# A change to a kernel

A Trainium2 kernel in raw Bass. Each change is traced through the code before it is run; then its result is given, and at the end why.

## The kernel

This version passes the check below. Parts that the changes do not touch are left out, as marked.

~~~python
from contextlib import ExitStack
import concourse.bass as bass
from concourse import mybir
F32 = mybir.dt.float32
F16 = mybir.dt.float16
I32 = mybir.dt.int32
BF16 = mybir.dt.bfloat16
ALU = mybir.AluOpType
ACT = mybir.ActivationFunctionType
AX_X = mybir.AxisListType.X
def gnn(nc, x, src, dst, edge_attr, edge_sh, Wq, Wang_k, Wlin_k, W1k, b1k, W2k, Wang_v, Wlin_v, W1v, b1v, W2v,
        Wdot, Wout, L_W1, L_b1, L_W2, L_b2, L_gamma, L_beta, out):
    N, D = x.shape
    E = src.shape[0]
    A = edge_attr.shape[1]
    HID = W1k.shape[1]
    DK = W2k.shape[1]
    HD = Wdot.shape[0]
    H = DK // HD
    L = L_W1.shape[0]
    P = 125
    NB = N // P
    T = E // P
    G = 4
    GE = G * P
    IT = E // (2 * GE)
    CH = 16
    CG = -(-E // (GE * CH))
    CE = CG * GE
    CHH = CH * H
    CUT = 4
    DP = CH * CUT
    DE = CE // CUT
    DF = E // DE
    BUF = 10000
    PIECES = [(0, 4), (4, 7), (7, 10), (10, 13)]
    NC = E // GE
    JA = 2
# ... lines 39 to 42 left out
    SA = NCA + NWA - 1
    RB = NC + NB - 1
    SB = -(-RB // 16) * 16
    SK = (8, 4)
    QA, QB = SA // SK[0], SB // SK[1]
    PW = NB * WA
    GW = 500 // WA
    NPAIR = SA // 2
# ... lines 51 to 53 left out
    IDX = [(2, 50), (50, 100), (100, 150), (150, NC)]
    TERMS = 6
# ... lines 56 to 58 left out
    BIG = -1.0e30
    V1 = D // H + 1
    W = H * V1
# ... lines 62 to 64 left out
    with ctx:
# ... lines 66 to 73 left out
        pens = dram("pens", (3, CH * CE + 8), BF16)
# ... lines 75 to 79 left out
        ident = sb("ident", [128, 128])
# ... lines 81 to 99 left out
        Wout_sb = sb("Wout_sb", [D, D])
        LW1 = sb("LW1", [D, L, D])
        LW2 = sb("LW2", [D, L, D])
        Lvec = sb("Lvec", [D, 4, L])
# ... lines 104 to 120 left out
        idx_src = sb("idx_src", [P, NC * G], I32)
# ... lines 122 to 150 left out
        not_first = mark_mem[:, 0:CE // 2].bitcast(BF16)
        not_last = bufP[:, 0:CE]
        dst_pair = bufR[0:DP, 7850:7850 + DE + 1].bitcast(I32)
        dst_ends = sb("dst_ends", [DP, 2], I32)
        dst_ends_f = sb("dst_ends_f", [DP, 2])
        pen_rows = bufP[0:DP, 0:3 * DE].rearrange("p (w e) -> p w e", w=3)
# ... lines 157 to 196 left out
        bank = [ctx.enter_context(nc.psum_tensor(f"bank{i}", [128, 512], F32)) for i in range(8)]
        turned = bank[1][0:TERMS * A, :].bitcast(BF16)[:, 0:2 * G * PW_T].rearrange("p (r e) -> p r e", r=2 * G)
        srcR, dstR, hiA, dlA, okA = (bufA[0:QA, k * SK[0] * GA:(k + 1) * SK[0] * GA].rearrange("s (k e) -> s k e", k=SK[0]) for k in range(5))
        dstRB = alpha_em[0:QB, 0:SK[1] * GE].rearrange("s (k e) -> s k e", k=SK[1])
        startB = [alpha_em[0:QA, 2000:2000 + NCA], alpha_em[0:QB, 2000 + NCA:2000 + NCA + NC]]
        junk = alpha_em[0:QA, 2600:2600 + NCA]
        deg0, deg1 = (alpha_em[0:100, 3000 + k * 1000:4000 + k * 1000] for k in range(2))
        s_ident0, s_ident, s_iota, s_identb = (sem(n) for n in ("s_ident0", "s_ident", "s_iota", "s_identb"))
        s_zero, s_weights, s_node_weights, s_x_loaded, s_first_dst = (sem(n) for n in ("s_zero", "s_weights", "s_node_weights", "s_x_loaded", "s_first_dst"))
        s_chain, s_pad = sem("s_chain"), sem("s_pad")
        s_start, s_startB, s_steps, s_rows = (sem(n) for n in ("s_start", "s_startB", "s_steps", "s_rows"))
        s_rowsF, s_tabT, s_tab, s_walk_st, s_walk = (sem(n) for n in ("s_rowsF", "s_tabT", "s_tab", "s_walk_st", "s_walk"))
        s_keepr, s_keepT, s_goal = (sem(n) for n in ("s_keepr", "s_keepT", "s_goal"))
        s_deg0, s_degrees, s_degT, s_flagT, s_flag = (sem(n) for n in ("s_deg0", "s_degrees", "s_degT", "s_flagT", "s_flag"))
        s_wangT, s_wang, s_wparts, s_wst = (sem(n) for n in ("s_wangT", "s_wang", "s_wparts", "s_wst"))
        s_xnT, s_xn, s_qT, s_qTc, s_qn, s_qnc, s_qst = (sem(n) for n in ("s_xnT", "s_xn", "s_qT", "s_qTc", "s_qn", "s_qnc", "s_qst"))
        s_attributes, s_x_rows, s_values_st, s_dl, s_q_now = ([sem(f"{n}{q}") for q in range(2)] for n in ("s_attributes", "s_x_rows", "s_values_st", "s_dl", "s_q_now"))
        s_idx_x, s_idx0, s_idx = sem("s_idx_x"), sem("s_idx0"), sem("s_idx")
# ... lines 215 to 218 left out
        s_gated, s_values, s_k, s_qk, s_alpha = (sem(n) for n in ("s_gated", "s_values", "s_k", "s_qk", "s_alpha"))
        s_cnt0, s_marked, s_counted, s_taken, s_narrowed, s_dropped = (sem(n) for n in ("s_cnt0", "s_marked", "s_counted", "s_taken", "s_narrowed", "s_dropped"))
        s_adj_st, s_adj_res_st = ([sem(f"{n}{k}") for k in range(2)] for n in ("s_adj_st", "s_adj_res_st"))
        s_afree = sem("s_afree")
        s_dpair0, s_dpair, s_pen_rows, s_pen_st, s_pen, s_not_first, s_not_last = (sem(n) for n in ("s_dpair0", "s_dpair", "s_pen_rows", "s_pen_st", "s_pen", "s_not_first", "s_not_last"))
# ... lines 224 to 242 left out
        def within(g):
            return not isinstance(g, int) or g < NC
# ... lines 245 to 248 left out
        def by_row(a):
            return a.rearrange("p (r k j h) -> p k j r h", r=CH, k=CG, j=G)
# ... lines 251 to 253 left out
        NGRP = len(NG)
        assert len(NA) == NGRP
        LG = [(l, d) for l in range(L) for d in range(NGRP)]
# ... lines 257 to 262 stand in the diff
                sp.dma_start(first_dst[:, :], dst.rearrange("(o c e) -> o c e", o=1, e=GA)[:, :, 0]).then_inc(s_first_dst, 16)
            sp.wait_ge(s_deg0, 1)
            sp.dma_start(deg0.bitcast(I32), dst.rearrange("(p e) -> p e", p=100)).then_inc(s_degrees, 16)
            sp.dma_start(deg1.bitcast(I32)[0:99, :], dst[256:256 + 99000].rearrange("(p e) -> p e", p=99)).then_inc(s_degrees, 16)
# ... lines 267 to 282 stand in the diff
                     (b1c[HID:, :], b1v.rearrange("(a b) -> a b", b=1)),
                     (Wang_sb[:, 0, :], Wang_k), (Wang_sb[:, 1, :], Wang_v)]
# ... lines 285 to 295 stand in the diff
                    for w, tab in enumerate((c_i[k], w_i[k])):
                        sp.dma_start(walk_dram[k, w, 0:SK[k] * q].rearrange("(k q) -> q k", k=SK[k]), tab[:, :]).then_inc(s_walk_st, 16)
                sp.wait_ge(s_walk_st, 64)
# ... lines 299 to 309 stand in the diff
            sp.wait_ge(s_pen_rows, 1)
            with nc.allow_non_contiguous_dma(reason="a single value behind the rows"):
                sp.dma_start(pens[:, 0:DP * DE].rearrange("w (p e) -> p w e", e=DE), pen_rows).then_inc(s_pen_st, 16)
                sp.dma_start(pens[0:1, DP * DE:DP * DE + 1], pen_rows[DP - 1:DP, 1, 0:1]).then_inc(s_pen_st, 16)
            sp.wait_ge(s_qnc, len(range(0, NB, 8)) + 1)
            sp.dma_start(q_table.rearrange("b p c -> p b c"), q_rows).then_inc(s_qst, 16)
            sp.wait_ge(s_dl_rows, 1)
            sp.dma_start(local_dst.rearrange("(k q) (j p) -> q k j p", k=SK[1], j=G), dl_rows).then_inc(s_dl_st, 16)
# ... lines 318 to 321 left out
            def one(view, i):
                return view[bass.ds(i, 1)] if not isinstance(i, int) else view[i:i + 1]
            def load_dl(i, q):
                sp.dma_start(dl[:, q, :], one(dl_v, i)[0, q].partition_broadcast(128)).then_inc(s_dl[q], 16)
# ... lines 326 to 346 left out
            def load_es(i, q):
                sp.dma_start(es[:, q, 0, :, :], one(ea_v, i)[0, q]).then_inc(s_attributes[q], 16)
                sp.dma_start(es[:, q, 1, :, :], one(sh_v, i)[0, q]).then_inc(s_attributes[q], 16)
            def store(i, q):
                sp.wait_ge(s_values, done(2 * i + q))
                sp.sem_inc(s_pad, 1)
                sp.dma_start(one(v_v, i)[0, q], vo_rows[:, q, :]).then_inc(s_values_st[q], 16)
# ... lines 354 to 361 left out
            sp.wait_ge(s_qst, 16)
            sp.wait_ge(s_pen_st, 32)
            for r in range(CH):
                sp.dma_start(pen[r * H:(r + 1) * H, :], pens[0, r * CE:r * CE + CE + 1].partition_broadcast(H)).then_inc(s_pen, 16)
# ... lines 366 to 386 left out
            def slot(i, q, pairs):
# ... lines 388 to 392 left out
                for m, k, seen in pairs:
# ... lines 394 to 410 left out
            for k in range(2):
                sp.wait_ge(s_adj_st[k], 16 * NPAIR + 16)
                sp.wait_ge(s_adj_res_st[k], 16)
            with sp.If(over_sp["reg"]):
                for k in range(2):
                    sp.wait_ge(s_adj_res_st[k], 16 * NPAIR + 16)
                sp.sem_inc(s_pad, 1)
            sp.sem_inc(s_afree, 1)
            with sp.Fori(IT, SB // 2 - 1) as i:
                for q in range(2):
                    next_block(q, 2 * i + q)
# ... lines 422 to 427 stand in the diff
                for u in range(0, NV, 2):
                    c = sp.value_load(walkB[0:1, 0, bass.ds(NV * i + u, 1)], min_val=0, max_val=NC - 1)
                    sp.wait_ge(s_weighted, NV * i + u + 1)
# ... lines 431 to 438 left out
            for n, (l, d) in enumerate(LG):
# ... lines 440 to 442 left out
                elif n == 0:
                    sp.wait_ge(s_summed, SB + 4)
# ... lines 445 to 450 left out
            for k, (g, m) in enumerate(NG):
# ... lines 452 to 456 left out
        def _(pool):
            pool.memset(ident[:, :], 0.0).then_inc(s_ident0, 1)
            pool.wait_ge(s_ident0, 1)
            pool.affine_select(out=ident[:, :], in_=ident[:, :], compare_op=ALU.not_equal, fill=1.0, base=0,
# ... lines 461 to 464 left out
            for k, q in enumerate((QA, QB)):
                pool.iota(step_i[k][:, :], pattern=[[q, SK[k]]], base=0, channel_multiplier=1).then_inc(s_iota, 1)
            pool.iota(chunk_i[:, :], pattern=[[1, NCA]], base=0, channel_multiplier=0).then_inc(s_iota, 1)
            pool.iota(dummy_i[:, :], pattern=[[0, SA // DUMMY], [1, DUMMY]], base=NWA, channel_multiplier=0).then_inc(s_iota, 1)
            pool.wait_ge(s_steps, 1)
            for rws, table, ci, n, e in ((dstRB, dst, c_i[1], SK[1], GE), (dstR, dst, c_i[0], SK[0], GA), (srcR, src, c_i[0], SK[0], GA)):
# ... lines 471 to 477 stand in the diff
                for j in range(G):
                    pool.indirect_dma_start(xg[:, q * G + j, :], None, x,
                                            bass.IndirectOffsetOnAxis(ap=idx_slot[:, q, j:j + 1], axis=0)).then_inc(s_x_rows[q], 16)
# ... lines 481 to 504 left out
            for g in range(NC - 4, NC - 2):
# ... lines 506 to 509 left out
            with pool.Fori(0, SB // NV) as i:
                for u in range(NV):
                    c = pool.value_load(walkB[0:1, 0, bass.ds(NV * i + u, 1)], min_val=0, max_val=NC - 1)
                    pool.wait_ge(s_product, NV * i + u + 1)
                    pool.wait_ge(s_values_ld[u], 16 * i + 16)
                    e = alpha_em[:, bass.ds(c * (G * H), G * H)].rearrange("p (j h) -> p j h", j=G)
                    pool.tensor_tensor(gs[:, u % 4, :, :].rearrange("p j (h v) -> p j h v", h=H),
                                       v_ring[0:P, u, :].rearrange("p (j h v) -> p j h v", j=G, h=H),
                                       e.unsqueeze(3).to_broadcast([P, G, H, V1]), ALU.mult).then_inc(s_weighted, 1)
        @block.scalar
# ... lines 520 to 525 stand in the diff
                act.wait_ge(s_xnT, k + 1)
                act.copy(fT[:, g * P:(g + m) * P], bank[k % 2][:, 0:m * P]).then_inc(s_xn, 1)
            for k, (g, m) in enumerate(NG):
                act.wait_ge(s_qT, k + 1)
                act.copy(h1T[0:DK, g * P:(g + m) * P], bank[2 + k % 2][0:DK, 0:m * P]).then_inc(s_qTc, 1)
            def index_x(i, q, g):
                act.wait_ge(s_turned, two_ago(g))
                act.copy(idx_slot[:, q, :], idx_src[:, bass.ds(g * G, G)]).then_inc(s_idx_x, 1)
            act.wait_ge(s_idx0, 16)
            index_x(0, 0, 0)
            index_x(0, 1, 1)
            def copies(g, q):
                act.wait_ge(s_turned, done(g))
                act.wait_ge(s_gated, two_ago(g))
                act.copy(xT[:, q, :], bank[0][:, 0:GE]).then_inc(s_xTc, 1)
# ... lines 541 to 551 left out
            def relu(g, q):
                act.wait_ge(s_hidden, done(g))
                act.wait_ge(s_edges, two_ago(g))
                act.activation(hidT[:, q, :], bank[1][:, 0:GE], ACT.Relu, bias=b1c[:, 0:1]).then_inc(s_hidc, 1)
# ... lines 556 to 582 left out
            def narrow(m, k, seen):
                act.wait_ge(s_taken, m + 3)
                act.wait_ge(s_adj_st[k], 32 * seen + 16)
                act.copy(cnt_bf[:, k, :, :], cnt[:, k, :, :]).then_inc(s_narrowed, 1)
            def slot(i, q, pairs):
# ... lines 588 to 595 left out
                for m, k, seen in pairs:
                    narrow(m, k, seen)
# ... lines 598 to 600 left out
                for m, k, seen in pairs:
# ... lines 602 to 609 left out
            act.wait_ge(s_idx, 16 * len(IDX))
# ... lines 611 to 626 left out
            for m, k, seen in one_pair(IT - 1, 1):
                narrow(m, k, seen)
                puts(m, k)
            for q in range(2):
# ... lines 631 to 639 stand in the diff
                         bank[1][:, 0:GE].rearrange("c (j p) -> c j p", j=G)).then_inc(s_ala, 1)
            def weights(a, b):
                for k in range(a, b):
                    if k % 2 == 1:
                        act.wait_ge(s_eT, k + 1)
                        act.copy(by_row(alpha_em)[:, k], bank[5][0:P, :].rearrange("p (j r h) -> p j r h", j=G, r=CH)).then_inc(s_eTa, 1)
            for n, (a, b) in enumerate(PIECES):
                act.wait_ge(s_sub, n + 1)
                act.activation(al[:, a * GE:b * GE], al[:, a * GE:b * GE], ACT.Exp).then_inc(s_exp, 1)
# ... lines 649 to 651 left out
            with act.Fori(0, SB // NV) as i:
                for u in range(1, NV, 2):
                    c = act.value_load(walkB[0:1, 0, bass.ds(NV * i + u, 1)], min_val=0, max_val=NC - 1)
# ... lines 655 to 660 left out
            for k, (g, m) in enumerate(NG):
                act.wait_ge(s_nfT, k + 1)
                act.copy(fT[:, g * P:(g + m) * P], bank[k % 2][:, 0:m * P]).then_inc(s_nfc, 1)
            def roots(n0):
                for k, (g, m) in enumerate(NG):
# ... lines 666 to 671 left out
            def split(n0, of, wait, also=None):
                for k in range(NGRP + 1):
                    if k < NGRP:
                        g, m = NG[k]
                        wait(k)
                        act.copy(parts[:, g:g + m, 0, :], of(k, g, m)).then_inc(s_high, 1)
# ... lines 678 to 685 left out
            for l in range(L):
                for k, (g, m) in enumerate(NG):
                    act.wait_ge(s_mlp1, l * NGRP + k + 1)
                    act.activation(h1T[:, g * P:(g + m) * P], bank[2 + k % 2][:, 0:m * P], ACT.Relu,
                                   bias=Lvec[:, 0, l:l + 1]).then_inc(s_mlp1c, 1)
                    act.wait_ge(s_mlp2, l * NGRP + k + 1)
                    act.activation(h2T[:, g * P:(g + m) * P], bank[4 + k % 2][:, 0:m * P], ACT.Relu,
                                   bias=Lvec[:, 1, l:l + 1]).then_inc(s_mlp2c, 1)
# ... lines 694 to 698 left out
        def _(pe):
# ... lines 700 to 707 left out
            pe.matmul(bank[4][0:QB, 0:NC], lhsT=ones[:, 0:QB], rhs=start_row[1][:, :], start=True, stop=True).then_inc(s_startB, 1)
            pe.wait_ge(s_degT, 1)
            pe.transpose(bank[6][0:1, 0:100], flag_col[:, :], ident[0:100, 0:100]).then_inc(s_flagT, 1)
            pe.wait_ge(s_weights, 16 * (11 + H))
            for w in range(2):
                mm = pe.transpose(bank[7][0:A, w * D:(w + 1) * D], Wang_sb[:, w, :], ident[:, :])
            mm.then_inc(s_wangT, 1)
            pe.wait_ge(s_x_loaded, 16)
            for k, (g, m) in enumerate(NG):
                if k >= 2:
                    pe.wait_ge(s_xn, k - 1)
                for b in range(m):
                    mm = pe.transpose(bank[k % 2][:, b * P:(b + 1) * P], x_nm[:, g + b, :], ident[0:P, 0:P])
                mm.then_inc(s_xnT, 1)
            for k, (g, m) in enumerate(NG):
# ... lines 723 to 728 left out
            for k, g in enumerate(range(0, NB, 8)):
                if k >= 1:
                    pe.wait_ge(s_qnc, k)
                for b in range(g, min(g + 8, NB)):
# ... lines 733 to 749 stand in the diff
            pe.wait_ge(s_keepr, 1)
            for h in range(2):
# ... lines 752 to 757 stand in the diff
                pe.wait_ge(s_xTc, one_ago(g))
                if not first:
                    pe.wait_ge(s_qk, g - 2)
# ... lines 761 to 765 left out
                for j in range(G):
                    mm = pe.transpose(bank[0][:, j * P:(j + 1) * P], xg[:, q * G + j, :], ident[0:P, 0:P])
                mm.then_inc(s_turned, 1)
            def features(q, g):
                pe.wait_ge(s_sTc, done(g))
                pe.wait_ge(s_gated, one_ago(g))
                for w in range(2):
                    pe.matmul(bank[2 + w][:, 0:GE], lhsT=W_st[:, 1 + w, :], rhs=sT[:, q, 1, :], start=True, stop=True)
                pe.wait_ge(s_hidc, one_ago(g))
                pe.matmul(bank[1][:, 0:GE], lhsT=W_st[:, 0, :], rhs=sT[:, q, 0, :], start=True, stop=True).then_inc(s_hidden, 1)
            def edges(q, g):
# ... lines 777 to 780 left out
                for j in range(G):
                    e = slice(j * P, (j + 1) * P)
                    pe.matmul(pair_bank(j // 2)[:, j % 2, 0:DK + D], lhsT=hidT[:, q, e], rhs=W2c[:, :], start=True, stop=True)
                    pe.matmul(pair_bank(j // 2)[:, j % 2, DK + D:], lhsT=yk[:, q, e], rhs=Wlk[:, :], start=True, stop=True)
                    mm = pe.matmul(bank[6][0:P, j * D:(j + 1) * D], lhsT=yv[:, q, e], rhs=Wlv[:, :], start=True, stop=True)
                mm.then_inc(s_edges, 1)
            def count(m, k):
                pe.wait_ge(s_marked, m + 1)
                pe.wait_ge(s_taken, m + 2)
                for t in range(2):
                    for j in range(JA):
                        mm = pe.matmul(bank[4][0:P, t * PW:(t + 1) * PW], lhsT=ohl[:, k, t, j, :], rhs=ohp[:, k, t, j, :],
                                       start=(j == 0), stop=(j == JA - 1))
                mm.then_inc(s_counted, 1)
            def q_edges(i, k, s, o=bank[0]):
                pe.wait_ge(s_ohT, done(s))
                pe.wait_ge(s_q_now[k], 16 * i + 16)
                for j in range(G):
                    for t in range(QP):
                        mm = pe.matmul(o[0:P, j * DK:(j + 1) * DK], lhsT=ohT[:, k, j * P:(j + 1) * P],
                                       rhs=q_now[0:P, k, t * DK:(t + 1) * DK], start=(t == 0), stop=(t == QP - 1))
                mm.then_inc(s_q_edges, 1)
            def slot(i, q, pairs):
                g = 2 * i + q
                if within(g + 1):
                    features(1 - q, g + 1)
                edges(q, g)
                m, k, seen = pairs[0]
# ... lines 809 to 821 stand in the diff
            for q in range(2):
                slot(0, q, two_pairs(q))
            with pe.Fori(1, TWO // 2) as i:
# ... lines 825 to 832 left out
            pe.wait_ge(s_hidc, done(NC - 1))
            with pe.Fori(IT, SB // 2) as i:
# ... lines 835 to 837 left out
            for k in range(CG):
# ... lines 839 to 841 left out
                for j in range(G):
                    mm = pe.transpose(bank[k % 2][:, j * P:(j + 1) * P], relaid[:, k, j].rearrange("p r h -> p (r h)"), ident[0:P, 0:P])
                mm.then_inc(s_alT, 1)
            pe.wait_ge(s_endsd, 1)
            for w in range(4):
                mm = pe.transpose(bank[2][0:1, w * CHH:(w + 1) * CHH], ends[:, w:w + 1], ident[:, :])
            mm.then_inc(s_endT, 1)
            pe.wait_ge(s_rowE, 1)
            for w in range(2):
                mm = pe.matmul(bank[3][:, w:w + 1], lhsT=row_c[:, w, :], rhs=ones[:, 0:1], start=True, stop=True)
            mm.then_inc(s_carT, 1)
            for n, (a, b) in enumerate(PIECES):
                pe.wait_ge(s_exp, n + 1)
                for k in range(a, b):
                    if k >= 2:
                        pe.wait_ge(s_eTa if k % 2 else s_eTc, k // 2)
                    for j in range(G):
                        mm = pe.transpose(bank[4 + k % 2][0:P, j * CHH:(j + 1) * CHH], al[:, k * GE + j:(k + 1) * GE:G], ident[:, :])
                    mm.then_inc(s_eT, 1)
            with pe.Fori(0, SB // 4) as i:
                for u in range(4):
# ... lines 863 to 866 left out
                    for j in range(G):
                        mm = pe.matmul(bank[u][0:P, 0:W], lhsT=oh[:, u, j, :], rhs=gs[:, u, j, :], start=(j == 0), stop=(j == G - 1))
                    mm.then_inc(s_product, 1)
            def out_rows(k):
# ... lines 871 to 874 left out
                for b in range(m):
                    mm = pe.matmul(bank[2 + k % 2][0:P, b * D:(b + 1) * D], lhsT=fT[:, (g + b) * P:(g + b + 1) * P], rhs=Wout_sb[:, :],
                                   start=True, stop=True)
                mm.then_inc(s_qn, 1)
            pe.wait_ge(s_node_weights, 16 * 7)
            for k, (g, m) in enumerate(NG):
# ... lines 881 to 883 left out
                for b in range(m):
                    mm = pe.transpose(bank[k % 2][:, b * P:(b + 1) * P], tmp[:, (g + b) * D:(g + b + 1) * D], ident[0:P, 0:P])
                mm.then_inc(s_nfT, 1)
# ... lines 887 to 891 left out
            def products(n, first, some=(0, NB)):
# ... lines 893 to 895 left out
                for b in range(*some):
                    for w in range(3):
                        mm = pe.matmul(o, lhsT=parts[:, b, w, :], rhs=cols[:, b], start=first and b == 0 and w == 0,
# ... lines 899 to 904 left out
            def mlp1(l, k):
# ... lines 906 to 909 left out
                pe.matmul(bank[2 + k % 2][:, 0:m * P], lhsT=LW1[:, l, :], rhs=fT[:, g * P:(g + m) * P], start=True, stop=True).then_inc(s_mlp1, 1)
            def mlp2(l, k):
# ... lines 912 to 915 left out
                pe.matmul(bank[4 + k % 2][:, 0:m * P], lhsT=LW2[:, l, :], rhs=h1T[:, g * P:(g + m) * P], start=True, stop=True).then_inc(s_mlp2, 1)
            def first_products(l, k):
# ... lines 918 to 924 left out
                mm = products(n, True, (g, g + m))
                if k == NGRP - 1:
                    mm.then_inc(s_main, 1)
            def x_turn(k):
# ... lines 929 to 932 left out
                for b in range(m):
                    mm = pe.transpose(bank[2 + k % 2][:, b * P:(b + 1) * P], x_nm[:, g + b, :], ident[0:P, 0:P])
                mm.then_inc(s_nfT, 1)
# ... lines 936 to 942 left out
            for l in range(L):
# ... lines 944 to 961 left out
                for k, (g, m) in enumerate(NG):
# ... lines 963 to 967 left out
                    for b in range(m):
                        mm = pe.transpose(bank[6 + k % 2][0:P, b * D:(b + 1) * D], fT[:, (g + b) * P:(g + b + 1) * P], ident[:, :])
                    mm.then_inc(s_backT, 1)
# ... lines 971 to 976 left out
        def _(dve):
            chain = [0]
            def link(ins):
                chain[0] += 1
                ins.then_inc(s_chain, 1)
                dve.wait_ge(s_chain, chain[0])
# ... lines 983 to 985 left out
            dve.sem_inc(s_taken, 2)
            dve.memset(dst_ends[:, :], -1)
            dve.memset(dst_pair, -1).then_inc(s_dpair0, 1)
# ... lines 989 to 1000 left out
            dve.wait_ge(s_first_dst, 16)
            C = 12582912.0
            def window(o, of, size, k):
                link(dve.tensor_scalar(o, of, (size - 1) / 2.0, 1.0 / size, ALU.subtract, ALU.mult))
                link(dve.tensor_scalar(o, o, C, None, ALU.add))
                link(dve.tensor_scalar(o, o, C, None, ALU.subtract))
            for k, (size, starts) in enumerate(((WA, first_dst[:, :]), (P, first_dst[:, 0:NCA:NCA // NC]))):
                window(start_row[k][:, :], starts, size, k)
                link(dve.tensor_tensor(start_row[k][:, :], start_row[k][:, :], chunk_i[:, 0:(NCA, NC)[k]], ALU.add))
# ... lines 1010 to 1012 left out
            link(dve.tensor_copy(startB[1], bank[4][0:QB, 0:NC]))
            for w, (q, size, last, n) in enumerate(((QA, WA, NWA + SA, NCA), (QB, P, NB - 1, NC))):
                link(dve.tensor_copy(step_f[w][:, :], step_i[w][:, :]))
                for k in range(SK[w]):
                    link(dve.tensor_scalar(junk[0:q, 1:n], startB[w][:, 1:n], step_f[w][:, k:k + 1], None, ALU.is_le))
                    link(dve.reduce_sum(c_f[w][:, k:k + 1], junk[0:q, 1:n], axis=AX_X))
                link(dve.tensor_tensor(w_f[w][:, :], step_f[w][:, :], c_f[w][:, :], ALU.subtract))
                link(dve.tensor_scalar(w_min[w][:, :], w_f[w][:, :], float(last), None, ALU.min))
                link(dve.tensor_scalar(wn_f[w][:, :], w_f[w][:, :], float(size), None, ALU.mult))
# ... lines 1022 to 1034 stand in the diff
            dve.sem_inc(s_degT, 1)
            dve.wait_ge(s_flagT, 1)
            link(dve.tensor_reduce(flag_f[:, 0:1], bank[6][0:1, 0:100], AX_X, ALU.max))
            link(dve.tensor_copy(flag_i[:, 0:1], flag_f[:, 0:1]))
            dve.sem_inc(s_flag, 1)
            dve.wait_ge(s_wang, 1)
            dve.wait_ge(s_weights, 16 * (11 + H))
# ... lines 1042 to 1047 left out
            dve.tensor_copy(ident_bf[:, :], ident[:, :]).then_inc(s_identb, 1)
            for k, g in enumerate(range(0, NB, 8)):
# ... lines 1050 to 1052 left out
            dve.wait_ge(s_qnc, len(range(0, NB, 8)))
            link(dve.memset(q_rows, 0.0))
            for t in range(QP):
                link(dve.tensor_copy(q_parts[:, :, t, :], qn))
# ... lines 1057 to 1062 stand in the diff
            link(dve.tensor_scalar(dl_rows, dstRB.rearrange("s k (p j) -> s k j p", j=G), -1.0, float(P), ALU.max, ALU.min))
            dve.sem_inc(s_dl_rows, 1)
            for k in range(SK[0]):
                link(dve.tensor_scalar(dlA[:, k, :], dstR[:, k, :].bitcast(I32), wn_f[0][:, k:k + 1], None, ALU.subtract))
            window(hiA, srcR.bitcast(I32), P, 0)
            link(dve.scalar_tensor_tensor(out=srcR, in0=hiA, scalar=-float(P), in1=srcR.bitcast(I32), op0=ALU.mult, op1=ALU.add))
            link(dve.tensor_scalar(okA, dlA, 0.0, None, ALU.is_ge))
            link(dve.scalar_tensor_tensor(out=okA, in0=dlA, scalar=float(WA), in1=okA, op0=ALU.is_lt, op1=ALU.mult))
            link(dve.scalar_tensor_tensor(out=dlA, in0=hiA, scalar=float(WA), in1=dlA, op0=ALU.mult, op1=ALU.add))
            link(dve.scalar_tensor_tensor(out=dlA, in0=dlA, scalar=1.0, in1=okA, op0=ALU.add, op1=ALU.mult))
            link(dve.tensor_scalar(dlA, dlA, 1.0, None, ALU.subtract))
# ... lines 1074 to 1083 stand in the diff
            dve.sem_inc(s_keepr, 1)
            link(dve.tensor_tensor(late_row[:, 0:SA - 1], walkA[:, 0:SA - 1], walkA[:, 1:SA], ALU.not_equal))
            link(dve.memset(late_row[:, SA - 1:SA], 1.0))
            link(dve.tensor_tensor(junk_row[:, :], walkA[:, :], dummy_i[:, :], ALU.subtract))
            link(dve.tensor_tensor(junk_row[:, :], junk_row[:, :], late_row[:, :], ALU.mult))
# ... lines 1089 to 1093 left out
            def gated(q, g):
# ... lines 1095 to 1097 left out
                dve.tensor_tensor(yk[:, q, :], xT[:, q, :], bank[2][:, 0:GE], ALU.mult)
                dve.tensor_tensor(yv[:, q, :], xT[:, q, :], bank[3][:, 0:GE], ALU.mult).then_inc(s_gated, 1)
            def keys(q, g, b):
                home = kt[:, bass.ds(g % RING, 1), 2 * b:2 * b + 2, :].rearrange("p o j k -> p (o j) k")
                dve.tensor_tensor(home, rad[:, q, 2 * b:2 * b + 2, 0:DK], pair_bank(b)[:, :, DK + D:], ALU.mult).then_inc(s_k, 1)
            def values(i, q):
                if not (isinstance(i, int) and i == 0):
                    dve.wait_ge(s_values_st[q], 16 * i)
                dve.tensor_tensor(vo[:, q, :, :].rearrange("p j (h v) -> p j h v", h=H)[:, :, :, 0:D // H],
                                  rad[:, q, :, DK:].rearrange("p j (h v) -> p j h v", h=H),
                                  bank[6][0:P, :].rearrange("p (j h v) -> p j h v", j=G, h=H), ALU.mult).then_inc(s_values, 1)
# ... lines 1109 to 1112 left out
            def chunk_of(s):
                return dve.value_load(walkB[0:1, 0, bass.ds(s, 1)], min_val=0, max_val=NC - 1)
            def scores(s, c, keys_made=None, of=bank[0]):
                dve.wait_ge(s_q_edges, done(s))
                dve.wait_ge(s_k, keys_made or 2 * s + 2)
                dve.tensor_tensor(qk[:, :, :], kt[:, bass.ds(c % RING, 1), :, :].rearrange("p o j k -> p (o j) k"),
                                  of[0:P, 0:G * DK].rearrange("p (j k) -> p j k", j=G), ALU.mult).then_inc(s_qk, 1)
                dve.wait_ge(s_qk, s + 1)
                dve.reduce_sum(part_alpha[:, :], qk[:, :, :].rearrange("p j (h k) -> p (j h) k", h=H), axis=AX_X).then_inc(s_reduced, 1)
            def add_scores(s, c):
                dve.wait_ge(s_reduced, s + 1)
                if not isinstance(s, int) or s >= 1:
                    dve.wait_ge(s_alpha, s)
                o = alpha_em[:, bass.ds(c * (G * H), G * H)]
                dve.tensor_tensor(o, o, part_alpha[:, :], ALU.add).then_inc(s_alpha, 1)
            def alpha(s, keys_made=None, of=bank[0]):
                c = chunk_of(s)
                scores(s, c, keys_made, of)
                add_scores(s, c)
            def mark(m, k):
                dve.wait_ge(s_counted, m + 1)
                for t in range(2):
                    for j in range(JA):
# ... lines 1136 to 1138 left out
            def take0(m, k):
                dve.wait_ge(s_counted, m + 3)
                dve.wait_ge(s_narrowed, m + 1)
                dve.wait_ge(s_taken, m + 2)
                dve.scalar_tensor_tensor(out=cnt[:, k, 0, :], in0=cnt[:, 1 - k, 1, :], scalar=keep[:, bass.ds(2 * m, 1)],
                                         in1=bank[4][0:P, 0:PW], op0=ALU.mult, op1=ALU.add).then_inc(s_half, 1)
            def take1(m, k):
                dve.wait_ge(s_half, m + 1)
                dve.scalar_tensor_tensor(out=cnt[:, k, 1, :], in0=cnt[:, k, 0, :], scalar=keep[:, bass.ds(2 * m + 1, 1)],
                                         in1=bank[4][0:P, PW:2 * PW], op0=ALU.mult, op1=ALU.add).then_inc(s_taken, 1)
            def drop(pairs):
                with dve.If(over):
                    for m, k, seen in pairs:
                        dve.wait_ge(s_narrowed, m + 3)
                        dve.wait_ge(s_taken, m + 3)
                        dve.wait_ge(s_adj_res_st[k], 32 * seen + 16)
# ... lines 1155 to 1159 left out
            dve.wait_ge(s_wst, 16 * TERMS)
# ... lines 1161 to 1163 left out
            dve.wait_ge(s_qst, 16)
# ... lines 1165 to 1169 left out
            def slot(i, q, pairs, before):
# ... lines 1171 to 1178 left out
                m, k, seen = pairs[0]
# ... lines 1180 to 1215 left out
            dve.wait_ge(s_alpha, SB)
# ... lines 1217 to 1219 left out
            dve.wait_ge(s_counted, NPAIR + 2)
            for a, b in PIECES:
                dve.tensor_copy(relaid[:, a:b].rearrange("p k j r h -> p (k j) r h"),
                                alpha_em.rearrange("p (r t h) -> p t r h", r=CH, h=H)[:, a * G:b * G]).then_inc(s_relaid, 1)
            for k in range(0, CG, 2):
                dve.wait_ge(s_alT, k + 1)
                dve.tensor_copy(al[:, k * GE:(k + 1) * GE].rearrange("c (p j) -> c j p", j=G),
                                bank[0][:, 0:GE].rearrange("c (j p) -> c j p", j=G)).then_inc(s_alc, 1)
            FIRST, LAST, INNER, LINK = range(4)
            dve.wait_ge(s_pen, 16 * CH)
# ... lines 1230 to 1236 left out
            dve.wait_ge(s_not_last, 16 * CH)
            dve.tensor_copy(ends[:, INNER:INNER + 1], not_last[:, 0:1])
            dve.tensor_copy(ends[:, LINK:LINK + 1], pen[:, CE:CE + 1]).then_inc(s_endsd, 1)
# ... lines 1240 to 1254 left out
            dve.wait_ge(s_not_first, 16 * CH)
# ... lines 1256 to 1262 left out
            def weights(a, b):
                for k in range(a, b):
                    if k % 2 == 0:
                        dve.wait_ge(s_eT, k + 1)
                        dve.tensor_copy(by_row(alpha_em)[:, k], bank[4][0:P, :].rearrange("p (j r h) -> p j r h", j=G, r=CH)).then_inc(s_eTc, 1)
# ... lines 1268 to 1423 left out
~~~

## The check

Each version is built for the chip and then run in the instruction-level simulator with its race detector on. The run must end, and the outputs must be finite and agree with the reference within bounds. A version can fail by a data race, a semaphore race, a deadlock, NaN or inf, wrong values, a read of memory that it has not written, or a refusal by the build. The simulator fills memory that was never written with NaN and refuses most reads of bytes that still belong to an earlier tile.

## Change 1, to the kernel above

~~~diff
--- before.py
+++ after.py
@@ -257,6 +257,8 @@
         def back_rows(k, g, m):
             return bank[6 + k % 2][0:P, 0:m * D].rearrange("p (b f) -> p b f", b=m)
         block = ctx.enter_context(nc.Block())
+        src_v = src.rearrange("(g p j) -> p g j", p=P, j=G)
+        rows_of = idx_src.rearrange("p (g j) -> p g j", j=G)
         @block.sync
         def _(sp):
             with nc.allow_non_contiguous_dma(reason="one value for each chunk"):
@@ -267,16 +269,6 @@
             sp.dma_start(deg1.bitcast(I32)[99:100, 0:E - 99256], dst[99256:E].rearrange("(p e) -> p e", p=1)).then_inc(s_degrees, 16)
             sp.dma_start(x_nm[:, :, :], x.rearrange("(b p) f -> p b f", p=P)).then_inc(s_x_loaded, 16)
             sp.wait_ge(s_zero, 1)
-            sp.wait_ge(s_dpair0, 1)
-            parts_of_rows = dst[0:DF * DE].rearrange("(p e) -> p e", e=DE)
-            whole_rows = dst[0:E // CE * CE].rearrange("(r e) -> r e", e=CE)
-            with nc.allow_non_contiguous_dma(reason="one value for each part of a row"):
-                sp.dma_start(dst_pair[0:DF, 1:DE + 1], parts_of_rows).then_inc(s_dpair, 16)
-                sp.dma_start(dst_pair[DF:DF + 1, 1:1 + E - DF * DE], dst[DF * DE:E].rearrange("(p e) -> p e", p=1)).then_inc(s_dpair, 16)
-                sp.dma_start(dst_pair[1:DF + 1, 0:1], parts_of_rows[:, DE - 1:DE]).then_inc(s_dpair, 16)
-                for u in range(CUT):
-                    sp.dma_start(dst_ends[u:DP - CUT:CUT, :], whole_rows[:, 0:CE:CE - 1]).then_inc(s_dpair, 16)
-                sp.dma_start(dst_ends[DP - CUT:DP, 0:1], dst[E // CE * CE:E // CE * CE + 1].partition_broadcast(CUT)).then_inc(s_dpair, 16)
             loads = [(Wq_sb[:, :], Wq), (Wlk[:, :], Wlin_k), (Wlv[:, :], Wlin_v),
                      (W_src[:, 0, 0:HID], W1k), (W_src[:, 0, HID:], W1v), (W2c[0:HID, 0:DK], W2k), (W2c[HID:, DK:], W2v),
                      (b1c[0:HID, :], b1k.rearrange("(a b) -> a b", b=1)),
@@ -285,11 +277,13 @@
             loads += [(Wdot_bd[h * HD:(h + 1) * HD, h * HD:(h + 1) * HD], Wdot) for h in range(H)]
             for a, b in loads:
                 sp.dma_start(a, b).then_inc(s_weights, 16)
-            src_v = src.rearrange("(g p j) -> p g j", p=P, j=G)
-            rows_of = idx_src.rearrange("p (g j) -> p g j", j=G)
-            sp.dma_start(rows_of[:, 0:2, :], src_v[:, 0:2, :]).then_inc(s_idx0, 16)
-            for a, b in IDX:
-                sp.dma_start(rows_of[:, a:b, :], src_v[:, a:b, :]).then_inc(s_idx, 16)
+            sp.wait_ge(s_dpair0, 1)
+            parts_of_rows = dst[0:DF * DE].rearrange("(p e) -> p e", e=DE)
+            whole_rows = dst[0:E // CE * CE].rearrange("(r e) -> r e", e=CE)
+            with nc.allow_non_contiguous_dma(reason="one value for each part of a row"):
+                sp.dma_start(dst_pair[0:DF, 1:DE + 1], parts_of_rows).then_inc(s_dpair, 16)
+                sp.dma_start(dst_pair[DF:DF + 1, 1:1 + E - DF * DE], dst[DF * DE:E].rearrange("(p e) -> p e", p=1)).then_inc(s_dpair, 16)
+                sp.dma_start(dst_pair[1:DF + 1, 0:1], parts_of_rows[:, DE - 1:DE]).then_inc(s_dpair, 16)
             sp.wait_ge(s_steps, 1)
             with nc.allow_non_contiguous_dma(reason="two numbers for each step"):
                 for k, q in enumerate((QA, QB)):
@@ -299,11 +293,8 @@
                 sp.dma_start(walkA[:, :], walk_dram[0, 1:2, :]).then_inc(s_walk, 16)
                 sp.dma_start(walkB[:, 0, :], walk_dram[1, 0:1, 0:SB]).then_inc(s_walk, 16)
                 sp.dma_start(walkB[:, 1, :], walk_dram[1, 1:2, 0:SB]).then_inc(s_walk, 16)
-                sp.dma_start(Wout_sb[:, :], Wout).then_inc(s_node_weights, 16)
-                sp.dma_start(LW1[:, :, :], L_W1.rearrange("l a b -> a l b")).then_inc(s_node_weights, 16)
-                sp.dma_start(LW2[:, :, :], L_W2.rearrange("l a b -> a l b")).then_inc(s_node_weights, 16)
-                for k, vec in enumerate((L_b1, L_b2, L_gamma, L_beta)):
-                    sp.dma_start(Lvec[:, k, :], vec.rearrange("l a -> a l")).then_inc(s_node_weights, 16)
+            for a, b in IDX[1:]:
+                sp.dma_start(rows_of[:, a:b, :], src_v[:, a:b, :]).then_inc(s_idx, 16)
             sp.wait_ge(s_wparts, 1)
             for t in range(TERMS):
                 sp.dma_start(W_st[t * A:(t + 1) * A, :, :], W_parts[:, W_PART[t], :, :]).then_inc(s_wst, 16)
@@ -422,6 +413,16 @@
                     next_row(i, q, 2 * i + q)
             sp.wait_ge(s_q_edges, one_ago(SB - 2))
             load_q(SB - 1, 1)
+            sp.wait_ge(s_taken, NPAIR + 2)
+            sp.wait_ge(s_alpha, SB - 1)
+            for r in range(CH):
+                sp.dma_start(not_first[r * H:(r + 1) * H, :], pens[1, r * CE:(r + 1) * CE].partition_broadcast(H)).then_inc(s_not_first, 16)
+            sp.dma_start(Wout_sb[:, :], Wout).then_inc(s_node_weights, 16)
+            sp.dma_start(LW1[:, :, :], L_W1.rearrange("l a b -> a l b")).then_inc(s_node_weights, 16)
+            sp.dma_start(LW2[:, :, :], L_W2.rearrange("l a b -> a l b")).then_inc(s_node_weights, 16)
+            with nc.allow_non_contiguous_dma(reason="a column for each layer"):
+                for k, vec in enumerate((L_b1, L_b2, L_gamma, L_beta)):
+                    sp.dma_start(Lvec[:, k, :], vec.rearrange("l a -> a l")).then_inc(s_node_weights, 16)
             over = over_sp["reg"]
             sp.wait_ge(s_sub, len(PIECES))
             with sp.Fori(0, SB // NV) as i:
@@ -471,7 +472,6 @@
                 for k in range(n):
                     pool.indirect_dma_start(rws[:, k, :].bitcast(I32), None, table.rearrange("(c e) -> c e", e=e),
                                             bass.IndirectOffsetOnAxis(ap=ci[:, k:k + 1], axis=0)).then_inc(s_rows, 16)
-            pool.wait_ge(s_qst, 16)
             def gather_x(q, g):
                 pool.wait_ge(s_idx_x, g + 1)
                 pool.sem_inc(s_pad, 1)
@@ -520,6 +520,14 @@
         def _(act):
             for s in (s_sTc, s_xTc, s_hidc, s_radc):
                 act.sem_inc(s, 2)
+            act.wait_ge(s_first_dst, 16)
+            act.dma_start(rows_of[:, 0:2, :], src_v[:, 0:2, :]).then_inc(s_idx0, 16)
+            act.dma_start(rows_of[:, IDX[0][0]:IDX[0][1], :], src_v[:, IDX[0][0]:IDX[0][1], :]).then_inc(s_idx, 16)
+            whole_rows = dst[0:E // CE * CE].rearrange("(r e) -> r e", e=CE)
+            with nc.allow_non_contiguous_dma(reason="one value for each part of a row"):
+                for u in range(CUT):
+                    act.dma_start(dst_ends[u:DP - CUT:CUT, :], whole_rows[:, 0:CE:CE - 1]).then_inc(s_dpair, 16)
+                act.dma_start(dst_ends[DP - CUT:DP, 0:1], dst[E // CE * CE:E // CE * CE + 1].partition_broadcast(CUT)).then_inc(s_dpair, 16)
             act.wait_ge(s_wangT, 1)
             act.copy(W_src[:, 1:3, :], bank[7][0:A, 0:2 * D].rearrange("p (w f) -> p w f", w=2)).then_inc(s_wang, 1)
             for k, (g, m) in enumerate(NG):
@@ -631,9 +639,9 @@
                 act.wait_ge(s_values_st[q], 16 * IT)
             act.wait_ge(s_turned, done(NC - 1))
             act.wait_ge(s_taken, NPAIR + 2)
-            for tile, w, landed in ((not_last, 2, s_not_last), (not_first, 1, s_not_first)):
-                for r in range(CH):
-                    act.dma_start(tile[r * H:(r + 1) * H, :], pens[w, r * CE:(r + 1) * CE].partition_broadcast(H)).then_inc(landed, 16)
+            for r in range(CH):
+                act.wait_ge(s_alpha, NC + r + 1)
+                act.dma_start(not_last[r * H:(r + 1) * H, :], pens[2, r * CE:(r + 1) * CE].partition_broadcast(H)).then_inc(s_not_last, 16)
             for k in range(1, CG, 2):
                 act.wait_ge(s_alT, k + 1)
                 act.copy(al[:, k * GE:(k + 1) * GE].rearrange("c (p j) -> c j p", j=G),
@@ -733,17 +741,17 @@
                     mm = pe.matmul(bank[4][0:P, (b - g) * DK:(b - g + 1) * DK], lhsT=h1T[0:DK, b * P:(b + 1) * P],
                                    rhs=Wdot_bd[:, :], start=True, stop=True)
                 mm.then_inc(s_qn, 1)
-            pe.wait_ge(s_wst, 16 * TERMS)
-            pe.wait_ge(s_identb, 1)
             n = 0
             for tab, q, js in ((dlA, QA, JA), (srcR, QA, JA), (dstRB, QB, G)):
                 pe.wait_ge(s_rowsF, 1 if q == QA else 2)
-                for k in range(SK[q == QB]):
+                for k in range(0, SK[q == QB], 2):
                     if n >= 2:
                         pe.wait_ge(s_tab, n - 1)
-                    for j in range(js):
-                        edges_j = slice(j * P, (j + 1) * P) if js == JA else slice(j, GE, G)
-                        mm = pe.transpose(bank[6 + n % 2][0:P, j * q:(j + 1) * q], tab[:, k, edges_j], ident[0:q, 0:q])
+                    for t in range(2):
+                        for j in range(js):
+                            edges_j = slice(j * P, (j + 1) * P) if js == JA else slice(j, GE, G)
+                            at = (t * js + j) * q
+                            mm = pe.transpose(bank[6 + n % 2][0:P, at:at + q], tab[:, k + t, edges_j], ident[0:q, 0:q])
                     mm.then_inc(s_tabT, 1)
                     n += 1
             pe.wait_ge(s_tab, n)
@@ -752,6 +760,8 @@
                 mm = pe.matmul(bank[6 + h][0:P, 0:SA // 2], lhsT=ones[:, 0:P], rhs=keep_row[:, h * (SA // 2):(h + 1) * (SA // 2)], start=True, stop=True)
             mm.then_inc(s_keepT, 1)
             pe.wait_ge(s_goal, 1)
+            pe.wait_ge(s_wst, 16 * TERMS)
+            pe.wait_ge(s_identb, 1)
             def turn(i, q, g, first=False):
                 pe.wait_ge(s_x_rows[q], 16 * G * i + 16 * G)
                 pe.wait_ge(s_part3, g + 1)
@@ -809,13 +819,13 @@
                 count(m, k)
                 if within(g + 2):
                     turn(i + 1, q, g + 2, isinstance(g, int) and g == 0)
-                for m, k, seen in pairs[1:]:
-                    count(m, k)
                 if within(g + 2):
                     pe.wait_ge(s_xTc, done(g + 2))
                 else:
                     pe.wait_ge(s_qk, g)
                 q_edges(i, q, g)
+                for m, k, seen in pairs[1:]:
+                    count(m, k)
             turn(0, 0, 0, True)
             features(0, 0)
             turn(0, 1, 1, True)
@@ -1022,13 +1032,6 @@
                 link(dve.tensor_copy(c_i[w][:, :], c_f[w][:, :]))
                 link(dve.tensor_copy(w_i[w][:, :], w_min[w][:, :]))
             dve.sem_inc(s_steps, 1)
-            dve.wait_ge(s_dpair, 16 * (4 + CUT))
-            link(dve.tensor_copy(dst_ends_f[:, :], dst_ends[:, :]))
-            dve.tensor_tensor(pen_rows[:, 0, :], dst_pair[:, 1:DE + 1], dst_pair[:, 0:DE], ALU.not_equal)
-            for w in range(2):
-                link(dve.tensor_scalar(pen_rows[:, 1 + w, :], dst_pair[:, 1:DE + 1], dst_ends_f[:, w:w + 1], BIG, ALU.not_equal, ALU.mult))
-            link(dve.tensor_scalar(pen_rows[:, 0, :], pen_rows[:, 0, :], BIG, None, ALU.mult))
-            dve.sem_inc(s_pen_rows, 1)
             dve.wait_ge(s_degrees, 48)
             link(dve.tensor_tensor(deg0, deg0.bitcast(I32), deg1.bitcast(I32), ALU.is_equal))
             link(dve.tensor_reduce(flag_col[:, :], deg0, AX_X, ALU.max))
@@ -1057,6 +1060,13 @@
                 if t < QP - 1:
                     link(dve.tensor_tensor(qn, qn, q_parts[:, :, t, :], ALU.subtract))
             dve.sem_inc(s_qnc, 1)
+            dve.wait_ge(s_dpair, 16 * (4 + CUT))
+            link(dve.tensor_copy(dst_ends_f[:, :], dst_ends[:, :]))
+            dve.tensor_tensor(pen_rows[:, 0, :], dst_pair[:, 1:DE + 1], dst_pair[:, 0:DE], ALU.not_equal)
+            for w in range(2):
+                link(dve.tensor_scalar(pen_rows[:, 1 + w, :], dst_pair[:, 1:DE + 1], dst_ends_f[:, w:w + 1], BIG, ALU.not_equal, ALU.mult))
+            link(dve.tensor_scalar(pen_rows[:, 0, :], pen_rows[:, 0, :], BIG, None, ALU.mult))
+            dve.sem_inc(s_pen_rows, 1)
             dve.wait_ge(s_rows, 16 * (2 * SK[0] + SK[1]))
             for k in range(SK[1]):
                 link(dve.tensor_scalar(dstRB[:, k, :], dstRB[:, k, :].bitcast(I32), wn_f[1][:, k:k + 1], None, ALU.subtract))
@@ -1074,10 +1084,10 @@
             dve.sem_inc(s_rowsF, 2)
             n = 0
             for tab, q, js in ((pairA, QA, JA), (loA, QA, JA), (dstB, QB, G)):
-                for k in range(SK[q == QB]):
+                for k in range(0, SK[q == QB], 2):
                     dve.wait_ge(s_tabT, n + 1)
-                    dve.tensor_copy(tab[:, k * q:(k + 1) * q, :].rearrange("p s j -> p j s"),
-                                    bank[6 + n % 2][0:P, 0:js * q].rearrange("p (j s) -> p j s", j=js)).then_inc(s_tab, 1)
+                    dve.tensor_copy(tab[:, k * q:(k + 2) * q, :].rearrange("p (t s) j -> p t j s", t=2),
+                                    bank[6 + n % 2][0:P, 0:2 * js * q].rearrange("p (t j s) -> p t j s", t=2, j=js)).then_inc(s_tab, 1)
                     n += 1
             dve.wait_ge(s_walk, 48)
             link(dve.tensor_tensor(keep_row[:, 1:SA], walkA[:, 1:SA], walkA[:, 0:SA - 1], ALU.is_equal))
~~~

### Trace

1. The hunks, in order.
 - Hunk 1: `src_v` and `rows_of` move to block level.
 - Hunk 2: SP loses the early `dst_pair`/`dst_ends` loads and the `dst_ends` loads altogether.
 - Hunk 3: SP loads `dst_pair` after the weights; the `s_idx0` load and the first `s_idx` piece leave SP.
 - Hunk 4: node weights leave this spot, and `IDX[1:]` is loaded here.
 - Hunk 5: SP loads `not_first` and the node weights after the step loop.
 - Hunk 6: Pool loses `wait_ge(s_qst, 16)`.
 - Hunk 7: ACT, at its start, loads `idx_src` pieces and `dst_ends`, after `s_first_dst`.
 - Hunk 8: ACT loads `not_last` row by row behind `s_alpha`.
 - Hunks 9 and 13: table transposes go two k at a time through banks 6 and 7.
 - Hunk 10: PE's `s_wst`/`s_identb` waits move later.
 - Hunk 11: `q_edges` moves before the second `count`.
 - Hunk 12: DVE's `pen_rows` block moves after the q work.

2. Sizes. `deg0` covers 100 rows of 1000, so E = 100000. GE = 500, so NC = 200, CG = ceil(200/16) = 13, CE = 6500, CUT = 4, DE = 1625, DP = 64, DF = 61. This agrees with `PIECES` ending at 13.

3. Hunk 1: are the views usable by both engines? They are plain access patterns over `src` and `idx_src`, defined before both bodies. SP and ACT write different column ranges: ACT writes groups 0 to 2 and 2 to 50, SP writes 50 to 100, 100 to 150 and 150 to 200. No byte is written twice.

4. `s_idx` count: one DMA from ACT and three from SP give 64, and ACT waits `16 * len(IDX)` = 64. Only the full total is awaited in the printed code, so mixing two queues cannot satisfy it early. `s_idx0` still gets 16 from one DMA.

5. `s_dpair` count: SP issues three DMAs, ACT issues CUT + 1 = 5. That is 8 × 16 = 128, and DVE waits `16 * (4 + CUT)` = 128. The full total makes every transfer land before DVE reads, so the count closes.

6. `dst_ends` before its loads: who writes it first? DVE issues `dve.memset(dst_ends[:, :], -1)` and then `dve.memset(dst_pair, -1).then_inc(s_dpair0, 1)`. In the old code SP issued all writes to both buffers behind `sp.wait_ge(s_dpair0, 1)`, which follows both memsets on DVE. In the new code SP keeps that wait for `dst_pair`. The `dst_ends` writes are now on ACT. What stands before them there?

7. ACT's stream from its start is entirely printed: four `act.sem_inc(s, 2)`, `act.wait_ge(s_first_dst, 16)`, two `idx_src` DMAs, then `act.dma_start(dst_ends[u:DP - CUT:CUT, :], ...)` for u = 0 to 3, then the one for rows 60 to 63. There is no wait on `s_dpair0`, nor on anything DVE increments.

8. Does `s_first_dst` carry the DVE order indirectly? Its only printed increment is SP's `sp.dma_start(first_dst[:, :], ...)`, the first instruction of SP's body under the `with`; the lines from `def back_rows` down to it are all printed in hunk 1's context, and no wait stands between. So SP issues it without any DVE event. DVE's own `wait_ge(s_first_dst, 16)` comes after the memsets, but a wait by DVE gives ACT nothing. Therefore nothing orders the memset of `dst_ends` with ACT's DMA writes to rows 0 to 63 of it. The engines have separate instruction streams and meet only through semaphores, as the Trainium skill's "Trainium Architecture — The Big Picture" states. In likely time the memset is early and the DMA takes about 2 µs, so the value would usually be right; the missing order remains on every schedule.

9. `dst_pair` itself: the SP loads keep `s_dpair0`. The three writes cover columns 1 to DE and column 0 of rows 1 to 61, disjoint. The moved DVE block waits 128 first. Cycle check: DVE's q work needs PE's `s_qn`, which needs weights that SP issues before its `s_steps` wait, and `s_steps` is incremented by DVE before the q work. SP then waits `s_wparts`, `s_pen_rows` and `s_qnc`. DVE does both of the last without needing SP in between in printed lines. Whether `dst_pair` or `pen_rows` shares bytes with q buffers lies in left-out lines.

10. Hunk 8: `act.wait_ge(s_alpha, NC + r + 1)` reaches 216 at r = 15. DVE raises `s_alpha` to SB, a multiple of 16 above NC + NB − 1. It is enough when NB is at least 10; N is not printed. `not_last` occupies `bufP`, whose row store finished earlier: SP waits `s_pen_st` 32 before the pen loads. DVE waits 16 * CH on each mark, and ACT issues 16 for `s_not_last` and SP 16 for `s_not_first`. These match.

11. Hunk 5: `not_first` lives in `mark_mem`, and SP first waits `s_taken` NPAIR + 2 and `s_alpha` SB − 1. Which of DVE's earlier buffers share `mark_mem` is in omitted lines. Seven node-weight DMAs remain for PE's `16 * 7`.

12. Hunks 9 and 13: SK is (8, 4), both even. Per trip the bank columns are 2·js·q: 4·QA for the A tables and 8·QB for B. The keep matmul puts SA/2 columns in a bank, so SA ≤ 1024, QA ≤ 128 and 4·QA ≤ 512. For QB, 8·QB = 2·SB fits 512 up to SB = 256. PE column (t·js + j)·q agrees with DVE's `(t j s)` view, and `(k + t)·q` agrees with `(t s)`. Trips are 4 + 4 + 2 = 10 on both sides. Trip n ≥ 2 waits `s_tab` n − 1, which frees bank 6 + n % 2 last used by n − 2.

13. Hunks 6, 10 and 11: Pool's dropped `s_qst` could only matter if `xg` shares memory with `q_rows`; those lines are left out. The PE waits still precede `turn(0, 0, 0, True)`. `q_edges` writes bank 0 and `count` bank 4, so swapping them shares no bank; the DVE slot order is not printed.

14. Weighing. The unordered write of `dst_ends` rests wholly on printed lines and holds on every schedule. It occurs at kernel start, earlier than the possible hang of step 10 or anything hidden in aliased buffers. The race detector is expected to report DVE's memset against ACT's DMA on `dst_ends`. The values alone would probably come out right, so a detector that missed it would leave a pass likely.

Verdict before the run: it fails with a data race (chance of passing: 17 in 100).

### Result

The version failed with a data race.

~~~text
RaceCondition: Single-core race (core 0)
WRITE(dst_ends) without proper synchronization with prior op WRITE(dst_ends) which is DVE instruction #1, but this WRITE is only synchronized with DVE instructions through #0. The current op is SDMA packets on HWDGE queue of Activation (qActDynamicHW) engines 0,1,2,3,4,5,6,7,8,9,10,11,12,13,14 (#2 on engine 0).
Prior Instruction I-8260 : DVE Memset out=[dt.int32@dst_ends_set:[[2, 64], [1, 2]]] mode=Const constant=4294967295 
Current Instruction I-2017 : ACT DMACopy out=[dt.int32@dst_ends_set:[[8, 15], [1, 2], [1, 1]]] in=[dt.int32@in_dst_dram_set:[[6500, 15], [6499, 2], [1, 1]]] queue=qActDynamicHW mode=Copy oob_is_err=True cce_op=AluOpType.bypass single_packet=False ant_dge_precooked=False  update:S[s_dpair]+=16
~~~

## Trying a fix

Steps 6 to 8 found this: the current operation is ACT's 15-row `dst_ends` DMA, the prior one DVE's memset (instruction #1), while ACT's order reaches only DVE #0. The repair needs `s_dpair0` on ACT, as SP had it, before all five `dst_ends` loads.

~~~diff
--- before.py
+++ after.py
@@ -524,4 +524,5 @@
             act.dma_start(rows_of[:, 0:2, :], src_v[:, 0:2, :]).then_inc(s_idx0, 16)
             act.dma_start(rows_of[:, IDX[0][0]:IDX[0][1], :], src_v[:, IDX[0][0]:IDX[0][1], :]).then_inc(s_idx, 16)
+            act.wait_ge(s_dpair0, 1)
             whole_rows = dst[0:E // CE * CE].rearrange("(r e) -> r e", e=CE)
             with nc.allow_non_contiguous_dma(reason="one value for each part of a row"):
~~~

`s_dpair0` is raised by the `dst_pair` memset, which follows the `dst_ends` memset on DVE, and the passing kernel relied on that same order. DVE raises it before its own `s_first_dst` wait, so a deadlock is unlikely, and no count changes. The main risk is a second fault that the early stop hid: the dropped `s_qst` wait on Pool, or shared bytes under the moved `pen_rows`, `not_last` and `not_first` work, all resting on left-out lines. Chance of passing: 77 in 100.

The patched version passed the check.

The pass confirms that the missing `s_dpair0` wait was the only fault the check finds; the patched version was not run on a chip. The patch cures the race: the five `dst_ends` loads and all later ACT work wait for DVE's memsets, while the two `idx_src` loads before the wait do not. The forecast's risks rested on left-out lines and did not appear in the simulator.

## Why change 1 failed

Before the change, `sp.wait_ge(s_dpair0, 1)` protected these loads; the change moved them to ACT and left the wait on SP. That wait covers the earlier memset of `dst_ends` too, because the VectorE queue is strict FIFO, as the Trainium skill's "PSUM — Partial Sum Buffer" states. A chip is exposed too: a memset landing after the DMA would leave -1 in `dst_ends`, though timing makes that unlikely.

The trace in hindsight. The forecast before the first run was right, and steps 6 to 8 decided it. Step 1 is false in "Hunks 9 and 13: table transposes": the DVE side is hunk 14, and hunk 13 is the second half of the `pen_rows` move. Step 12 repeats "Hunks 9 and 13". Step 10 is false in "a multiple of 16 above NC + NB − 1": SB is at least that and may equal it; the bound NB of at least 10 still holds. Step 13 claims too much in "could only matter if `xg` shares memory with `q_rows`": SP issues that store after waits on DVE, so the dropped wait also ordered Pool after earlier work on other buffers. Steps 9, 10, 11 and 13 rested partly on left-out lines; the patched version shows no failure there in the simulator.

To carry over. When a DMA moves to another engine's queue, list the waits that stood before it on the old queue, and check that every order they gave which the DMA needs, such as the one after the memset of its destination, still holds on the new queue, through the same wait or another.
